# A change to a kernel

A Trainium2 kernel in raw Bass. Each change is traced through the code before it is run; then its result is given, and at the end why.

## The inputs

From the reference program:

~~~python
kernel_name = 'mk_conv_seq_d2_conv_nhwc128_r4_c4fa64'
~~~

The reference program's inputs, by name, type and shape:

~~~text
x: float32 [1, 64, 64, 32]
L0_conv_tm_ln_in_w: float32 [2, 32]
L0_conv_tm_ln_in_b: float32 [2, 32]
L0_conv_tm_ap_w: float32 [2, 32, 32]
L0_conv_tm_ap_b: float32 [2, 32]
L0_conv_tm_ag_w: float32 [2, 32, 32]
L0_conv_tm_ag_b: float32 [2, 32]
L0_conv_tm_bp_w: float32 [2, 32, 32]
L0_conv_tm_bp_b: float32 [2, 32]
L0_conv_tm_bg_w: float32 [2, 32, 32]
L0_conv_tm_bg_b: float32 [2, 32]
L0_conv_tm_g_w: float32 [2, 32, 32]
L0_conv_tm_g_b: float32 [2, 32]
L0_conv_tm_lnout_w: float32 [2, 32]
L0_conv_tm_lnout_b: float32 [2, 32]
L0_conv_tm_zo_w: float32 [2, 32, 32]
L0_conv_tm_zo_b: float32 [2, 32]
L0_conv_ta_ln_w: float32 [2, 32]
L0_conv_ta_ln_b: float32 [2, 32]
L0_conv_ta_q_w: float32 [2, 32, 128]
L0_conv_ta_k_w: float32 [2, 32, 128]
L0_conv_ta_v_w: float32 [2, 32, 128]
L0_conv_ta_b_w: float32 [2, 32, 4]
L0_conv_ta_g_w: float32 [2, 32, 128]
L0_conv_ta_g_b: float32 [2, 128]
L0_conv_ta_o_w: float32 [2, 128, 32]
L0_conv_ta_o_b: float32 [2, 32]
L0_conv_pt_ln_w: float32 [32]
L0_conv_pt_ln_b: float32 [32]
L0_conv_pt_1_w: float32 [32, 128]
L0_conv_pt_1_b: float32 [128]
L0_conv_pt_2_w: float32 [128, 32]
L0_conv_pt_2_b: float32 [32]
L1_conv_w1: float32 [32, 8]
L1_conv_b1: float32 [8]
L1_conv_gamma: float32 [8]
L1_conv_beta: float32 [8]
L1_conv_mean: float32 [8]
L1_conv_var: float32 [8]
L1_conv_w2: float32 [8, 200]
L1_conv_b2: float32 [200]
~~~

## The kernel

This version passes the check below. Parts that the changes do not touch are left out, as marked.

~~~python
from contextlib import ExitStack
import concourse.bass as bass
from concourse import mybir
ALU = mybir.AluOpType
ACT = mybir.ActivationFunctionType
F32 = mybir.dt.float32
F32R = mybir.dt.float32r
AX_X = mybir.AxisListType.X
N = 64
C = 32
GB = 128 // C
RB = N // GB
F = RB * N
HALF = F // 2
HB = RB // 2
H = 4
CH = C // 2
TAPS = 25
KS = 5
PAD = KS // 2
# ... lines 21 to 24 left out
for _s in range(2):
    for _n in ("lnin_w", "lnin_b", "lnout_w", "lnout_b", "zb"):
        VEC[f"tm{_s}_{_n}"] = len(VEC)
    for _n in ("ln_w", "ln_b", "ob"):
# ... lines 29 to 38 stand in the diff
        def sb(name, cols, dt=F32, parts=128):
            return ctx.enter_context(nc.sbuf_tensor(name, [parts, cols], dt))
# ... lines 41 to 47 stand in the diff
                if name.startswith(norm + "_"):
                    return "ln_" + name[len(norm) + 1:], 2 * NORMS.index(norm)
            for kind in ("tm", "ta"):
                if name[:2] == kind and name[2] in "01" and name[3] == "_":
                    return kind + name[3:], int(name[2]) * RAISES.get(name[4:], 2)
            return name, 0
        def sig(name):
            name = shared(name)[0]
            if name not in signals:
                signals[name] = ctx.enter_context(nc.semaphore(name))
            return signals[name]
        def at(name, count):
            return shared(name)[1] + count
        psum = ctx.enter_context(nc.psum_tensor("psum", [128, 8 * HALF], F32))
        bank = [psum[:, i * HALF:(i + 1) * HALF] for i in range(8)]
        z0R = sb("z0R", F)
        z0T = sb("z0T", F)
        vec = sb("vec", NVEC)
# ... lines 66 to 72 stand in the diff
            return vec[:, VEC[name]:VEC[name] + 1]
        def K(name):
            i = CONST.index(name)
            return cst[:, 128 * i:128 * i + 128]
        halfgb = sb("halfgb", 4)
        selr = sb("selr", 128, F32R, parts=2)
        rows = sb("rows", 2 * 512, F32R, parts=2)
# ... lines 80 to 90 stand in the diff
        bhi = sb("bhi", H * N, F32R)
        bst = sb("bst", 2 * H * N, F32R)
# ... lines 93 to 95 left out
        NE = 4
        soft = sb("soft", 8 * HALF)
# ... lines 98 to 113 stand in the diff
        tB = og[:, 2 * F:3 * F]
        upd = og[:, 3 * F:4 * F]
        brow = y[0:16, :]
        z1T = sb("z1T", F)
# ... lines 118 to 125 stand in the diff
        ivw2raw = gth[:, 0:TAPS * 128]
        w2hi = Y[:, 0:TAPS * 128].bitcast(F32R)
        hid = [og[:, i * HALF:(i + 1) * HALF] for i in range(4)]
        xpad = soft[:, 0:PH * PW]
# ... lines 130 to 138 stand in the diff
        def half(buf, ch):
            return buf[:, ch * HALF:(ch + 1) * HALF]
# ... lines 141 to 145 left out
        def window(ch, dr, dn):
            r0 = PAD + HB * ch + dr
            return xpad_v[:, r0:r0 + HB, PAD + dn:PAD + dn + N]
        def rows8(ap):
            return ap.rearrange("p (a b) -> p a b", b=N)
        TILES = 16
# ... lines 152 to 160 stand in the diff
        TAP_ORDER = sorted(range(TAPS), key=lambda p: (p % KS != PAD, p))
        PAIRS = 11
        SUMS = [(2 * i, 2 * i + 1) for i in range(PAIRS)] + [(i,) for i in range(2 * PAIRS, TAPS)]
        def kern_banks(i):
            return psum[:, (2 + 2 * (i % 3)) * HALF:(4 + 2 * (i % 3)) * HALF]
        LN = {
# ... lines 167 to 177 left out
        def _(sp):
            sp.dma_start(z0R[:, :], z_rows).then_inc(sig("in_z0R"), 16)
            sp.dma_start(cst[:, :], consts).then_inc(sig("in_const"), 16)
            sp.dma_start(vec[:, :], vecs).then_inc(sig("in_vec"), 16)
            sp.dma_start(tmw[:, :], tm_w).then_inc(sig("in_tmw"), 16)
            sp.dma_start(z0T[:, :], z_cols).then_inc(sig("in_z0T"), 16)
            def relayout(i, name):
                sp.wait_ge(sig(f"{name}_permuted"), at(f"{name}_permuted", 1))
                sp.dma_start(hop[i][:, :], perm[i][:, :]).then_inc(sig(f"{name}_hop"), 16)
                sp.wait_ge(sig(f"{name}_hop"), at(f"{name}_hop", 16))
                for g in range(GB):
                    sp.dma_start(arrive[i][g * C:(g + 1) * C, :].rearrange("c (s f) -> c s f", s=GB),
                                 hop[i][:, g * RB * RB:(g + 1) * RB * RB].rearrange("(s c) f -> c s f", s=GB),
                                 ).then_inc(sig(f"{name}_arrived"), 16)
# ... lines 192 to 197 stand in the diff
                sp.wait_ge(sig(f"{st}_bias_hop"), at(f"{st}_bias_hop", 16))
                for part in range(2):
# ... lines 200 to 206 stand in the diff
            for ch in range(2):
                sp.wait_ge(sig("inv_result"), at("inv_result", ch + 1))
                sp.dma_start(out[:, ch * HALF:(ch + 1) * HALF], half(res, ch)).then_inc(sig("stored"), 16)
            sp.wait_ge(sig("stored"), at("stored", 32))
        @block.gpsimd
        def _(pool):
            pool.dma_start(selraw[:, :], selrow).then_inc(sig("in_rows"), 16)
            pool.dma_start(rowraw[:, :], tm_rows).then_inc(sig("in_rows"), 16)
            pool.dma_start(qk[:, :], ta_qk).then_inc(sig("in_qk"), 16)
            pool.dma_start(taw[:, :], ta_w).then_inc(sig("in_taw"), 16)
            pool.dma_start(ptw[:, :], pt_w).then_inc(sig("in_ptw"), 16)
            pool.dma_start(ivw1[:, :], inv_w1).then_inc(sig("in_ivw1"), 16)
            pool.dma_start(ivw2raw, inv_w2).then_inc(sig("in_ivw2"), 16)
            def permute(i, name, src, ready):
                pool.wait_ge(sig(ready), at(ready, 2))
                pool.tensor_copy(perm[i][:, :].rearrange("p (g n r) -> p r g n", g=GB, n=RB),
                                 src[:, :].rearrange("p (r g n) -> p r g n", g=GB, n=RB)).then_inc(sig(f"{name}_permuted"), 1)
            def settle(i, name, dst):
                pool.wait_ge(sig(f"{name}_arrived"), at(f"{name}_arrived", 16 * GB))
                pool.tensor_copy(dst[:, :].rearrange("p (r s n) -> p r s n", s=GB, n=RB),
                                 arrive[i][:, :].rearrange("p (s r n) -> p r s n", s=GB, n=RB)).then_inc(sig(f"{name}_settled"), 1)
            permute(0, "z1", z1T, "tm0_z")
# ... lines 229 to 239 stand in the diff
                    if t >= 2:
                        pool.wait_ge(sig(f"{st}_ptrans"), at(f"{st}_ptrans", t - 1))
                    pool.tensor_tensor(
                        PN[t % 2][:, :].rearrange("p (a k) -> p a k", k=N),
# ... lines 244 to 250 stand in the diff
            normalise("ta1")
            pool.wait_ge(sig("ta1_probs"), at("ta1_probs", TILES))
            pool.memset(xpad[:, :], 0.0).then_inc(sig("xpad_zero"), 1)
            for i in range(PAIRS):
                pool.wait_ge(sig("inv_prod"), 2 * i + 2)
                if i >= NSUM:
                    pool.wait_ge(sig("inv_acc"), i - NSUM + 1)
                pool.tensor_tensor(psums[i % NSUM], prod[2 * i % NPROD], prod[(2 * i + 1) % NPROD], ALU.add).then_inc(sig("inv_sum"), 1)
        @block.scalar
        def _(act):
            def layer_norm(name, then_tanh=True):
                src, dst, sset, cb, vb, w, eps = LN[name]
                nc.scalar.preload_act_table_set("natural_log_exp_and_others")
                for ch in range(2):
                    act.wait_ge(sig(f"{name}_centered"), at(f"{name}_centered", ch + 1))
                    nc.scalar.activation(half(sq[sset], ch), bank[cb[ch]][:, :], ACT.Square).then_inc(sig(f"{name}_sq"), 1)
# ... lines 267 to 287 left out
            def tm_rest(st, s):
                for ch in range(2):
                    act.wait_ge(sig(f"{st}_gproj"), at(f"{st}_gproj", ch + 1))
                    act.wait_ge(sig("halfgb"), at("halfgb", 1))
                    nc.scalar.activation(half(th, ch), bank[ch][:, :], ACT.Tanh, bias=halfgb[:, s:s + 1],
                                         scale=0.5).then_inc(sig(f"{st}_gtanh"), 1)
                for b in (0, 2):
                    act.wait_ge(sig(f"{st}_t"), at(f"{st}_t", b + 1))
                    nc.scalar.activation(tP[:, :].rearrange("m (n g c) -> m c g n", g=GB, c=C)[:, 8 * b:8 * b + 8],
                                         bank[4 + b][0:64, :].rearrange("m (c g n) -> m c g n", c=8, g=GB),
                                         ACT.Copy).then_inc(sig(f"{st}_tP_act"), 1)
                act.wait_ge(sig(f"{st}_ttr"), at(f"{st}_ttr", 1))
                nc.scalar.activation(sorted_cols(half(tB, 0)), raw_cols(bank[2][:, :]), ACT.Copy).then_inc(sig(f"{st}_tB_act"), 1)
# ... lines 301 to 307 left out
            def attention(st, s):
                layer_norm(f"{st}_ln")
                for ch in range(2):
# ... lines 311 to 320 stand in the diff
                    src = bank[6 + FILL.index(kind) % 2]
# ... lines 322 to 334 stand in the diff
                        act.wait_ge(sig(f"{st}_shifted"), at(f"{st}_shifted", t + 1))
                        nc.scalar.activation(E_[t % NE], E_[t % NE], ACT.Exp).then_inc(sig(f"{st}_exp"), 1)
                    if t < len(FILL_STEPS):
                        for kind in FILL_STEPS[t]:
                            fill(kind)
                    if t >= LAG_P:
# ... lines 341 to 344 left out
                        nc.scalar.activation(PT[u % 2], bank[2 + u % 2], ACT.Copy).then_inc(sig(f"{st}_PT"), 1)
# ... lines 346 to 362 left out
        def _(dve):
            def layer_norm(name):
                src, dst, sset, cb, vb, w, eps = LN[name]
                for ch in range(2):
                    dve.wait_ge(sig(f"{name}_rstd"), at(f"{name}_rstd", ch + 1))
                    nc.vector.tensor_tensor(half(xn[sset], ch), bank[cb[ch]][:, :], half(rstd[sset], ch),
                                            ALU.mult).then_inc(sig(f"{name}_xn"), 1)
                    dve.wait_ge(sig(f"{name}_xn"), at(f"{name}_xn", ch + 1))
                    nc.vector.tensor_scalar(half(dst, ch), half(xn[sset], ch), V(w + "_w"), V(w + "_b"),
                                            ALU.mult, ALU.add).then_inc(sig(f"{name}_x"), 1)
            dve.wait_ge(sig("in_vec"), at("in_vec", 16))
            nc.vector.tensor_scalar(halfgb[:, :], vec[:, VEC["tm0_gb"]:VEC["tm0_gb"] + 4], 0.5, None, ALU.mult).then_inc(sig("halfgb"), 1)
# ... lines 375 to 377 left out
            dve.wait_ge(sig("rows_hi"), at("rows_hi", 1))
# ... lines 379 to 385 stand in the diff
                    for i2 in range(2):
                        for ch in range(2):
                            src = slice(64 * i2, 64 * i2 + 64)
                            last = nc.vector.scalar_tensor_tensor(
                                ab[64 * ch:64 * ch + 64, (2 * u + i2) * 128:(2 * u + i2 + 1) * 128].rearrange("p (g k) -> p g k", g=GB),
                                abth[src, (u % 2) * 256:(u % 2) * 256 + 256].rearrange("p (g k) -> p g k", g=GB)[:, :, C * ch:C * ch + C], 1.0,
# ... lines 392 to 398 stand in the diff
                for b in (1, 3):
                    dve.wait_ge(sig(f"{st}_t"), at(f"{st}_t", b + 1))
                    nc.vector.tensor_copy(tP[:, :].rearrange("m (n g c) -> m c g n", g=GB, c=C)[:, 8 * b:8 * b + 8],
# ... lines 402 to 407 stand in the diff
                    dve.wait_ge(sig(name), at(name, 1))
                for ch in range(2):
                    dve.wait_ge(sig(f"{st}_zo"), at(f"{st}_zo", ch + 1))
                    nc.vector.scalar_tensor_tensor(half(upd, ch), bank[6 + ch][:, :], V(f"{st}_zb"), half(g, ch),
                                                   ALU.add, ALU.mult).then_inc(sig(f"{st}_upd"), 1)
# ... lines 413 to 462 stand in the diff
                        dve.wait_ge(sig(f"{st}_scores"), at(f"{st}_scores", t + 1))
# ... lines 464 to 467 left out
                        nc.vector.tensor_tensor(E_[t % NE].rearrange("p (a k) -> p a k", k=N), sc,
                                                mx[:, 8 * t:8 * t + 8].unsqueeze(2).broadcast_to([128, 8, N]),
                                                ALU.subtract).then_inc(sig(f"{st}_shifted"), 1)
                    if 1 <= t <= TILES:
                        u = t - 1
                        dve.wait_ge(sig(f"{st}_exp"), at(f"{st}_exp", u + 1))
                        nc.vector.tensor_reduce(rsum[:, 8 * u:8 * u + 8], E_[u % NE].rearrange("p (a k) -> p a k", k=N),
                                                AX_X, ALU.add).then_inc(sig(f"{st}_sum"), 1)
                        dve.wait_ge(sig(f"{st}_sum"), at(f"{st}_sum", u + 1))
                        nc.vector.reciprocal(rinv[:, 8 * u:8 * u + 8], rsum[:, 8 * u:8 * u + 8]).then_inc(sig(f"{st}_rinv"), 1)
                    if t >= LAG_A:
                        u = t - LAG_A
# ... lines 480 to 492 stand in the diff
                    dve.wait_ge(sig(f"{st}_oproj"), at(f"{st}_oproj", ch + 1))
                    nc.vector.scalar_tensor_tensor(half(znew, ch), bank[ch], V(f"{st}_ob"), half(zres, ch),
                                                   ALU.add, ALU.add).then_inc(sig(f"{st}_z"), 1)
# ... lines 496 to 498 left out
            for n in range(1, 8, 2):
# ... lines 500 to 502 left out
                nc.vector.tensor_scalar(hid[n % 4][:, :], bank[4 + n % 4][:, :], V("pt_b1"), 0.0, ALU.add, ALU.max).then_inc(sig("pt_hdve"), 1)
            dve.wait_ge(sig("xpad_zero"), at("xpad_zero", 1))
            for ch in range(2):
                dve.wait_ge(sig("pt_hused"), at("pt_hused", 4 * ch + 4))
                nc.vector.scalar_tensor_tensor(window(ch, 0, 0), rows8(bank[ch][:, :]), V("pt_b2"), rows8(half(z4T, ch)),
                                               ALU.add, ALU.add).then_inc(sig("pt_z"), 1)
# ... lines 509 to 512 left out
                nc.vector.scalar_tensor_tensor(half(zst, ch), half(zhi, ch).bitcast(F32), V("lo_z"), half(zr, ch),
                                               ALU.mult, ALU.add).then_inc(sig("inv_zst"), 1)
            for i, p in enumerate(TAP_ORDER):
# ... lines 516 to 524 left out
                nc.vector.scalar_tensor_tensor(rows8(prod[i % NPROD]), rows8(kern_banks(i)),
                                               vec[:, VEC["b2"] + p:VEC["b2"] + p + 1],
                                               xpad_v[:, p % KS:p % KS + RB, p // KS:p // KS + N],
                                               ALU.add, ALU.mult).then_inc(sig("inv_prod"), 1)
        @block.tensor
        def _(pe):
            mm = nc.tensor.matmul
            def layer_norm(name, waits):
                src, dst, sset, cb, vb, w, eps = LN[name]
                for ch in range(2):
# ... lines 535 to 537 left out
                    mm(o, K("center"), rhs, start=True, stop=True).then_inc(sig(f"{name}_centered"), 1)
                for ch in range(2):
                    pe.wait_ge(sig(f"{name}_sq"), at(f"{name}_sq", ch + 1))
# ... lines 541 to 546 stand in the diff
                pe.wait_ge(sig("in_tmw"), at("in_tmw", 16))
                for u in range(8):
# ... lines 549 to 554 stand in the diff
                       skip_group_check=True).then_inc(sig(f"{st}_abproj"), 1)
            def gate_projection(st, s, src, src_name, waits):
                for ch in range(2):
# ... lines 558 to 560 left out
                    mm(bank[ch][:, :], tmw[:, s * 768 + 512:s * 768 + 640], half(src, ch), start=True, stop=True).then_inc(sig(f"{st}_gproj"), 1)
            def triangle(st, lhs_kind):
                pe.wait_ge(sig(f"{st}_ab"), at(f"{st}_ab", 8))
                for c in range(C):
# ... lines 565 to 567 left out
                    last = mm(bank[4 + c // 8][0:64, (c % 8) * N:(c % 8 + 1) * N].rearrange("p (g r) -> p g r", g=GB),
# ... lines 569 to 571 left out
            def triangle_back(st, s):
                pe.wait_ge(sig(f"{st}_tP_act"), at(f"{st}_tP_act", 2))
                pe.wait_ge(sig(f"{st}_tP_dve"), at(f"{st}_tP_dve", 2))
                for n in range(RB):
                    last = nc.tensor.transpose(bank[2 + n // HB][:, (n % HB) * N:(n % HB + 1) * N],
                                               tP[:, n * 128:(n + 1) * 128], K("ident")[0:64, 0:64])
                    if n % HB == HB - 1:
                        last.then_inc(sig(f"{st}_ttr"), 1)
                layer_norm(f"{st}_lno", ([(f"{st}_tB_act", 1), (f"{st}_gtanh", 2)], [(f"{st}_tB_dve", 1)]))
                for ch in range(2):
                    pe.wait_ge(sig(f"{st}_lno_x"), at(f"{st}_lno_x", ch + 1))
                    mm(bank[6 + ch][:, :], tmw[:, s * 768 + 640:s * 768 + 768], half(y, ch), start=True, stop=True).then_inc(sig(f"{st}_zo"), 1)
            ab_projections("tm0", 0)
            gate_projection("tm0", 0, xg, "tm0_lng_x", ([("tm0_lng_xn", 1)], [("tm0_lng_xn", 2)]))
            triangle("tm0", 0)
            triangle_back("tm0", 0)
# ... lines 588 to 629 stand in the diff
                pe.wait_ge(sig(f"{st}_brow"), at(f"{st}_brow", 2))
                for t in range(TILES + LAG_A):
                    if t < TILES:
# ... lines 633 to 643 stand in the diff
                        last.then_inc(sig(f"{st}_scores"), 1)
                    if t < len(FILL_STEPS):
                        for kind in FILL_STEPS[t]:
                            fill(kind)
                    if LAG_P <= t < TILES + LAG_P:
# ... lines 649 to 652 left out
                        for k in range(4):
                            last = nc.tensor.transpose(bank[2 + u % 2][:, 128 * k:128 * k + 128],
                                                       PN[u % 2][:, 128 * k:128 * k + 128], K("ident"))
                        last.then_inc(sig(f"{st}_ptrans"), 1)
                    if t >= LAG_A:
                        u = t - LAG_A
# ... lines 659 to 674 stand in the diff
                for ch in range(2):
                    for b in range(GB):
# ... lines 677 to 681 left out
                        last = mm(o, wohalf[:, s * C:(s + 1) * C], q, start=True, stop=True, skip_group_check=True)
                    last.then_inc(sig(f"{st}_oproj"), 1)
# ... lines 684 to 688 left out
            for n in range(9):
# ... lines 690 to 697 left out
                if n >= 1:
# ... lines 699 to 701 left out
                    mm(bank[ch][C * g:C * g + C, :], ptw[:, 128:160], hid[u % 4][:, :], start=True, stop=True,
                       skip_group_check=True).then_inc(sig("pt_hused"), 1)
# ... lines 704 to 712 left out
            for j, taps in enumerate(SUMS):
                while kern < min(TAPS, taps[-1] + 1 + AHEAD):
# ... lines 715 to 717 left out
                    for ch in range(2):
                        last = mm(half(kern_banks(kern), ch), w2s[:, p * 128:(p + 1) * 128], half(zst, ch), start=True, stop=True)
# ... lines 720 to 727 left out
                for ch in range(2):
                    last = mm(bank[ch], K("ident"), half(term, ch), start=(j == 0), stop=(j == len(SUMS) - 1))
                last.then_inc(sig("inv_acc"), 1)
def kernel(**inputs):
# ... lines 732 to 738 left out
    def diag(w):
        o = np.zeros((GB, C, GB, w.shape[1]), f4)
        for g in range(GB):
            o[g, :, g] = w
        return o.reshape(128, -1)
    def rep(v):
        return np.tile(v, (GB,) + (1,) * (v.ndim - 1))
    z = a["x"][0]
    vecs = np.zeros((128, NVEC), f4)
    def put(name, v):
        vecs[:, VEC[name]] = v
# ... lines 750 to 760 left out
    for n, k in (("bn_b1", "inv_b1"), ("bn_gamma", "inv_gamma"), ("bn_beta", "inv_beta"), ("bn_mean", "inv_mean"), ("bn_var", "inv_var")):
        put(n, zparts(a[k]))
    put("eps5", 1e-5); put("eps5x16", 16e-5); put("eps3", 1e-3)
# ... lines 764 to 769 stand in the diff
    eye = np.eye(128, dtype=f4)
    mean = diag(np.full((C, C), 1.0 / C, f4))
    pair = (p[:, None] % N == p[None, :] % N).astype(f4)
    bdscale = diag(np.full((C, C), 1.0 / np.sqrt(C), f4))
# ... lines 774 to 776 left out
    for s in range(2):
# ... lines 778 to 780 left out
        tm_w.append(diag(columns({k: a[f"tm_{k}_w"][s] for k in ("ap", "bp", "ag", "bg")})))
        tm_w += [diag(a["tm_g_w"][s]), diag(a["tm_zo_w"][s])]
        row = np.tile(columns({k: a[f"tm_{k}_b"][s] for k in ("ap", "bp", "ag", "bg")}), GB)
# ... lines 784 to 790 stand in the diff
            w = a[k][s].reshape(C, H, C).transpose(2, 1, 0)
            ta_qk.append(np.tile(w[:, :, None, :], (1, 1, GB, 1)).reshape(C, H * 128))
    w2 = a["inv_w2"].reshape(G8, TAPS, G8)
    w2s = np.zeros((GB, 4, G8, TAPS, GB, 4, G8), f4)
# ... lines 795 to 808 left out
    for name, v in arrays.items():
        arrays[name] = np.ascontiguousarray(v)
        args.append(nc.dram_tensor(name, v.shape, F32, kind="ExternalInput").ap())
    args.append(nc.dram_tensor("result", (128, F), F32, kind="ExternalOutput").ap())
# ... lines 813 to 815 left out
~~~

## The check

Each version is built for the chip and then run in the instruction-level simulator with its race detector on. The run must end, and the outputs must be finite and agree with the reference within bounds. A version can fail by a data race, a semaphore race, a deadlock, NaN or inf, wrong values, a read of memory that it has not written, or a refusal by the build. The simulator fills memory that was never written with NaN and refuses most reads of bytes that still belong to an earlier tile.

## Change 1, to the kernel above

~~~diff
--- before.py
+++ after.py
@@ -29,10 +29,11 @@
         VEC[f"ta{_s}_{_n}"] = len(VEC)
 for _n in ("pt_w", "pt_b", "pt_b1", "pt_b2", "bn_b1", "bn_gamma", "bn_beta", "bn_mean", "bn_var",
            "tm0_gb", "tm1_gb", "ta0_gb", "ta1_gb",
-           "eps5", "eps5x16", "eps3", "mask_g0", "mask_g1", "lo_z", "lo_w", "lo_pair", "lo_row"):
+           "eps5", "eps5x16", "eps3", "mask_g0", "mask_g1", "lo_z", "lo_w", "lo_q", "lo_pair", "lo_row"):
     VEC[_n] = len(VEC)
 VEC["b2"] = len(VEC)
 NVEC = VEC["b2"] + TAPS
+TAW = 2 * 128 + GB * H + C
 CONST = ("ident", "center", "mean", "bdscale", "pair")
 def build_program(nc, z_rows, z_cols, vecs, consts, selrow, tm_w, tm_rows, ta_w, ta_qk, pt_w, inv_w1, inv_w2, out):
     with ExitStack() as ctx:
@@ -41,7 +42,7 @@
         signals = {}
         NORMS = ("tm0_ln", "tm0_lng", "tm0_lno", "tm1_ln", "tm1_lno", "ta0_ln", "ta1_ln", "pt_ln")
         RAISES = {"abproj": 8, "abtanh": 8, "ab": 8, "t": 4, "tB_act": 1, "tB_dve": 1, "bhi": 1, "braw": 32, "bias_hop": 16,
-                  "yproj": 8, "y_act": 4, "y_dve": 4, "fill": 16, "fill_act": 16}
+                  "yproj": 4, "fill": 20, "fill_act": 20, "xhi": 1, "xlo": 1, "xstacked": 16 * GB * 4}
         RAISES.update({k: 16 for k in ("scores", "max", "shifted", "exp", "sum", "rinv", "probs", "ptrans", "PT", "av", "og")})
         def shared(name):
             for norm in NORMS:
@@ -66,7 +67,7 @@
         cst = sb("cst", 128 * len(CONST))
         selraw = sb("selraw", 128, parts=2)
         tmw = sb("tmw", 2 * 768)
-        taw = sb("taw", 2 * 688)
+        taw = sb("taw", 2 * TAW)
         ptw = sb("ptw", 160)
         ivw1 = sb("ivw1", 128)
         def V(name):
@@ -80,11 +81,13 @@
         pairr = sb("pairr", 128, F32R)
         wyh = sb("wyh", 2 * H * 128)
         wohalf = sb("wohalf", 2 * C)
+        wvg = sb("wvg", 2 * 256, F32R)
         bnscale = sb("bnscale", 4)
         w2s = sb("w2s", TAPS * 128, F32R)
+        xstack = sb("xstack", GB * F, F32R)
         Y = sb("Y", H * F)
         xbd = sb("xbd", RB * 128)
-        vbd = sb("vbd", RB * GB * 2 * 64)
+        vals = sb("vals", 8 * HALF)
         gth = sb("gth", GB * F)
         og = sb("og", GB * F)
         braw = sb("braw", H * N)
@@ -98,16 +101,16 @@
         E_ = [soft[:, i * HALF:(i + 1) * HALF] for i in range(NE)]
         PN = [soft[:, i * HALF:(i + 1) * HALF] for i in (4, 5)]
         PT = [soft[:, i * HALF:(i + 1) * HALF] for i in (6, 7)]
-        sq = [sb("sq", F), Y[:, 0:F]]
-        logv = [sb("logv", F), Y[:, F:2 * F]]
-        rstd = [sb("rstd", F), Y[:, 2 * F:3 * F]]
-        xn = [sb("xn", F), Y[:, 3 * F:4 * F]]
+        lnroom = sb("lnroom", 4 * F)
+        sq, logv, rstd, xn = [[room[:, i * F:(i + 1) * F] for room in (lnroom, Y)] for i in range(4)]
         x = sb("x", F)
         y = sb("y", F)
         gate = sb("gate", F)
         gateR = sb("gateR", F)
         th = sb("th", F)
         xg = gateR
+        xhi, xlo = th[:, :].bitcast(F32R), gateR[:, :].bitcast(F32R)
+        wvghi = xstack[:, 0:512]
         abth = soft[:, 4 * HALF:5 * HALF]
         ab = xbd
         tP = og[0:64, 0:2 * F]
@@ -118,8 +121,8 @@
         z1R = sb("z1R", F)
         z2R = sb("z2R", F)
         z2T, z4T, z3T = z0R, z0T, z1R
-        perm = [vbd[:, 0:F], vbd[:, F:2 * F], gate]
-        arrive = [vbd[:, 2 * F:3 * F], vbd[:, 3 * F:4 * F], z1T]
+        perm = [vals[:, 0:F], vals[:, F:2 * F], gate]
+        arrive = [vals[:, 2 * F:3 * F], vals[:, 3 * F:4 * F], z1T]
         qk = soft[0:32, 0:2 * 2 * H * 128]
         rowraw = gate[0:2, :]
         rowhi = th[0:2, :].bitcast(F32R)
@@ -130,9 +133,9 @@
         zr = og[:, 2 * F:3 * F]
         zhi = og[:, 3 * F:4 * F].bitcast(F32R)
         zst = sb("zst", F, F32R)
-        NPROD, NSUM = 6, 3
-        prod = [gth[:, i * F:(i + 1) * F] for i in range(4)] + [vbd[:, i * F:(i + 1) * F] for i in range(2)]
-        psums = [vbd[:, i * F:(i + 1) * F] for i in range(2, 2 + NSUM)]
+        NPROD, NSUM = 8, 4
+        prod = [gth[:, i * F:(i + 1) * F] for i in range(4)] + [vals[:, i * F:(i + 1) * F] for i in range(4)]
+        psums = [lnroom[:, i * F:(i + 1) * F] for i in range(NSUM)]
         res = Y[:, 0:F]
         hop = [nc.dram_tensor(f"hop{i}", (128, F), F32, kind="Internal").ap() for i in range(3)]
         bias_hop = [nc.dram_tensor(f"bias_hop{i}", (GB * H, F), F32, kind="Internal").ap() for i in range(2)]
@@ -152,9 +155,9 @@
         LAG_P, LAG_A = 3, 4
         def tile_of(t):
             return t // 8, 2 * (t % 8)
-        YRING = (0, 1, 2, 3, 6, 7)
-        FILL_STEPS = (("v0", "g0"), ("v1", "g2"), ("v2",), ("v3", "g1"), ("v4", "g3"), ("v5",), ("v6", "g4"), ("v7", "g6"),
-                      ("g5",), ("g7",))
+        YBANKS = (2, 3, 6, 7)
+        FILL_STEPS = (("y0",), ("y1",), ("y2", "v0"), ("y3", "g0", "g2"), ("v1",), ("v2",), ("v3",), ("v4", "g1"),
+                      ("v5", "g3"), ("v6",), ("v7", "g4"), ("g6",), ("g5",), ("g7",))
         FILL = [k for step in FILL_STEPS for k in step]
         def filled(kind):
             return FILL.index(kind) + 1
@@ -192,6 +195,12 @@
             relayout(0, "z1")
             relayout(1, "gate1")
             relayout(2, "z2")
+            def stack(st, blocks):
+                for part, src, ready in ((0, xhi, "xhi"), (1, xhi, "xhi"), (2, xlo, "xlo"), (3, xlo, "xlo")):
+                    sp.wait_ge(sig(f"{st}_{ready}"), at(f"{st}_{ready}", 1))
+                    for g in blocks:
+                        sp.dma_start(xstack[part * C:(part + 1) * C, g * F:(g + 1) * F].bitcast(F32),
+                                     src[g * C:(g + 1) * C, :].bitcast(F32)).then_inc(sig(f"{st}_xstacked"), 16)
             def pair_bias(st, s):
                 sp.wait_ge(sig(f"{st}_brow"), at(f"{st}_brow", 2))
                 sp.dma_start(bias_hop[s][:, :], brow).then_inc(sig(f"{st}_bias_hop"), 16)
@@ -200,7 +209,9 @@
                     sp.dma_start(braw[part * N:(part + 1) * N, :].rearrange("q (h k) -> q h k", h=H),
                                  bias_hop[s].rearrange("(h g) (r k) -> (g r) h k", h=H, k=N)).then_inc(sig(f"{st}_braw"), 16)
             pair_bias("ta0", 0)
+            stack("ta0", range(GB))
             pair_bias("ta1", 1)
+            stack("ta1", range(GB))
             sp.wait_ge(sig("pt_z"), at("pt_z", 2))
             sp.dma_start(xpad_v[C:128, 0:PAD, :], xpad_v[0:128 - C, RB:RB + PAD, :]).then_inc(sig("halo"), 16)
             sp.dma_start(xpad_v[0:128 - C, PAD + RB:PH, :], xpad_v[C:128, PAD:2 * PAD, :]).then_inc(sig("halo"), 16)
@@ -229,11 +240,6 @@
             permute(1, "gate1", gate, "tm1_gate")
             settle(0, "z1", z1R)
             settle(1, "gate1", gateR)
-            pool.wait_ge(sig("z1_settled"), at("z1_settled", 1))
-            pool.wait_ge(sig("gate1_settled"), at("gate1_settled", 1))
-            for h2 in range(2):
-                off = vbd[64 * h2:64 * h2 + 64, :].rearrange("p (a h c) -> p a h c", h=2, c=C)[:, :, 1 - h2, :]
-                pool.memset(off, 0.0).then_inc(sig("vbd_zero"), 1)
             def normalise(st):
                 for t in range(TILES):
                     pool.wait_ge(sig(f"{st}_rinv"), at(f"{st}_rinv", t + 1))
@@ -244,7 +250,6 @@
                         E_[t % NE][:, :].rearrange("p (a k) -> p a k", k=N),
                         rinv[:, 8 * t:8 * t + 8].unsqueeze(2).broadcast_to([128, 8, N]), ALU.mult,
                     ).then_inc(sig(f"{st}_probs"), 1)
-            pool.wait_ge(sig("vbd_zero"), 2)
             permute(2, "z2", z2R, "tm1_z")
             settle(2, "z2", z2T)
             normalise("ta0")
@@ -311,10 +316,9 @@
                     act.wait_ge(sig(f"{st}_bproj"), at(f"{st}_bproj", ch + 1))
                     nc.scalar.activation(brow[:, ch * HALF:(ch + 1) * HALF], bank[4 + ch][0:16, :],
                                          ACT.Copy).then_inc(sig(f"{st}_brow"), 1)
-                for n in range(0, 8, 2):
-                    act.wait_ge(sig(f"{st}_yproj"), at(f"{st}_yproj", n + 1))
-                    nc.scalar.activation(Y[:, n * HALF:(n + 1) * HALF], bank[YRING[n % 6]], ACT.Copy).then_inc(sig(f"{st}_y_act"), 1)
-                act.wait_ge(sig("vbd_zero"), at("vbd_zero", 2))
+                for h in (0, 2):
+                    act.wait_ge(sig(f"{st}_yproj"), at(f"{st}_yproj", h + 1))
+                    nc.scalar.activation(Y[:, h * F:h * F + HALF], bank[YBANKS[h]], ACT.Copy).then_inc(sig(f"{st}_y_act"), 1)
                 def fill(kind):
                     n = int(kind[1])
                     act.wait_ge(sig(f"{st}_fill"), at(f"{st}_fill", filled(kind)))
@@ -322,13 +326,10 @@
                     if kind[0] == "g":
                         op = nc.scalar.activation(gth[:, n * HALF:(n + 1) * HALF], src, ACT.Tanh,
                                                   bias=halfgb[:, 2 + s:3 + s], scale=0.5)
+                    elif kind[0] == "y":
+                        op = nc.scalar.activation(Y[:, n * F + HALF:(n + 1) * F], src, ACT.Copy)
                     else:
-                        for i2 in range(2):
-                            for h2 in range(2):
-                                r0 = (2 * n + i2) * GB * 128
-                                op = nc.scalar.activation(
-                                    vbd[64 * h2:64 * h2 + 64, r0:r0 + GB * 128].rearrange("p (a h c) -> p a h c", h=2, c=C)[:, :, h2, :],
-                                    src[64 * i2:64 * i2 + 64, :].rearrange("p (a h c) -> p a h c", h=2, c=C)[:, :, h2, :], ACT.Copy)
+                        op = nc.scalar.activation(vals[:, n * HALF:(n + 1) * HALF], src, ACT.Copy)
                     op.then_inc(sig(f"{st}_fill_act"), 1)
                 for t in range(TILES + LAG_P):
                     if t < TILES:
@@ -379,7 +380,40 @@
             nc.vector.scalar_tensor_tensor(rows[:, :], rowhi.bitcast(F32), V("lo_row")[0:2, :], rowraw[:, :],
                                            ALU.mult, ALU.add).then_inc(sig("rows_ready"), 1)
             layer_norm("tm0_ln")
+            dve.wait_ge(sig("in_const"), at("in_const", 16))
+            nc.vector.tensor_copy(pairr[:, :], K("pair")).then_inc(sig("pair_ready"), 1)
+            for s in range(2):
+                dve.wait_ge(sig("qk_product"), at("qk_product", s + 1))
+                nc.vector.tensor_tensor(wyh[:, s * 512:(s + 1) * 512].rearrange("p (h m) -> p h m", h=H),
+                                        bank[6 + s][:, :].rearrange("p (h m) -> p h m", h=H),
+                                        K("bdscale").unsqueeze(1).broadcast_to([128, H, 128]), ALU.mult).then_inc(sig("wyh_ready"), 1)
             layer_norm("tm0_lng")
+            def involution_weights():
+                dve.wait_ge(sig("in_ivw2"), at("in_ivw2", 16))
+                nc.vector.tensor_copy(w2hi, ivw2raw).then_inc(sig("w2_hi"), 1)
+                dve.wait_ge(sig("w2_hi"), at("w2_hi", 1))
+                nc.vector.scalar_tensor_tensor(w2s[:, :], w2hi.bitcast(F32), V("lo_w"), ivw2raw,
+                                               ALU.mult, ALU.add).then_inc(sig("w2_ready"), 1)
+            def other_weights():
+                dve.wait_ge(sig("in_taw"), at("in_taw", 16))
+                for s in range(2):
+                    nc.vector.tensor_scalar(wohalf[:, s * C:(s + 1) * C], taw[:, s * TAW + 272:s * TAW + 304], 0.5, None,
+                                            ALU.mult).then_inc(sig("wo_ready"), 1)
+                nc.vector.tensor_copy(wvghi.rearrange("p (s m) -> p s m", s=2),
+                                      taw[:, :].rearrange("p (s m) -> p s m", s=2)[:, :, 0:256]).then_inc(sig("wvg_hi"), 1)
+                dve.wait_ge(sig("wvg_hi"), at("wvg_hi", 1))
+                nc.vector.scalar_tensor_tensor(wvg[:, :].rearrange("p (s m) -> p s m", s=2),
+                                               wvghi.bitcast(F32).rearrange("p (s m) -> p s m", s=2), V("lo_q"),
+                                               taw[:, :].rearrange("p (s m) -> p s m", s=2)[:, :, 0:256],
+                                               ALU.mult, ALU.add).then_inc(sig("wvg_ready"), 1)
+                dve.wait_ge(sig("bn_std"), at("bn_std", 1))
+                nc.vector.reciprocal(bnscale[:, 1:2], bnscale[:, 0:1]).then_inc(sig("bn_a"), 1)
+                dve.wait_ge(sig("bn_a"), at("bn_a", 1))
+                nc.vector.tensor_tensor(bnscale[:, 2:3], bnscale[:, 1:2], V("bn_gamma"), ALU.mult).then_inc(sig("bn_b"), 1)
+                nc.vector.tensor_tensor(bnscale[:, 0:1], V("bn_b1"), V("bn_mean"), ALU.subtract).then_inc(sig("bn_b"), 1)
+                dve.wait_ge(sig("bn_b"), at("bn_b", 2))
+                nc.vector.scalar_tensor_tensor(bnscale[:, 3:4], bnscale[:, 0:1], bnscale[:, 2:3], V("bn_beta"),
+                                               ALU.mult, ALU.add).then_inc(sig("bn_ready"), 1)
             def ab_product(st):
                 for u in range(8):
                     dve.wait_ge(sig(f"{st}_abtanh"), at(f"{st}_abtanh", u + 1))
@@ -392,7 +426,7 @@
                                 bank[4 + u % 4][src, :].rearrange("p (g k) -> p g k", g=GB)[:, :, C * ch:C * ch + C],
                                 ALU.add, ALU.mult)
                     last.then_inc(sig(f"{st}_ab"), 1)
-            def tm_rest(st, s, g, zres, znew, others):
+            def tm_rest(st, s, g, zres, znew, others, weights):
                 for ch in range(2):
                     dve.wait_ge(sig(f"{st}_gtanh"), at(f"{st}_gtanh", ch + 1))
                     nc.vector.tensor_scalar(half(gate, ch), half(th, ch), 0.5, 0.5, ALU.mult, ALU.add).then_inc(sig(f"{st}_gate"), 1)
@@ -402,6 +436,7 @@
                                           bank[4 + b][0:64, :].rearrange("m (c g n) -> m c g n", c=8, g=GB)).then_inc(sig(f"{st}_tP_dve"), 1)
                 dve.wait_ge(sig(f"{st}_ttr"), at(f"{st}_ttr", 2))
                 nc.vector.tensor_copy(sorted_cols(half(tB, 1)), raw_cols(bank[3][:, :])).then_inc(sig(f"{st}_tB_dve"), 1)
+                weights()
                 layer_norm(f"{st}_lno")
                 dve.wait_ge(sig(f"{st}_gate"), at(f"{st}_gate", 2))
                 for name in others:
@@ -413,50 +448,30 @@
                     dve.wait_ge(sig(f"{st}_upd"), at(f"{st}_upd", ch + 1))
                     nc.vector.tensor_tensor(half(znew, ch), half(upd, ch), half(zres, ch), ALU.add).then_inc(sig(f"{st}_z"), 1)
             ab_product("tm0")
-            tm_rest("tm0", 0, gate, z0T, z1T, ())
+            tm_rest("tm0", 0, gate, z0T, z1T, (), involution_weights)
             layer_norm("tm1_ln")
             ab_product("tm1")
-            dve.wait_ge(sig("in_const"), at("in_const", 16))
-            nc.vector.tensor_copy(pairr[:, :], K("pair")).then_inc(sig("pair_ready"), 1)
-            for s in range(2):
-                dve.wait_ge(sig("qk_product"), at("qk_product", s + 1))
-                nc.vector.tensor_tensor(wyh[:, s * 512:(s + 1) * 512].rearrange("p (h m) -> p h m", h=H),
-                                        bank[s][:, :].rearrange("p (h m) -> p h m", h=H),
-                                        K("bdscale").unsqueeze(1).broadcast_to([128, H, 128]), ALU.mult).then_inc(sig("wyh_ready"), 1)
-            dve.wait_ge(sig("in_taw"), at("in_taw", 16))
-            for s in range(2):
-                nc.vector.tensor_scalar(wohalf[:, s * C:(s + 1) * C], taw[:, s * 688 + 656:s * 688 + 688], 0.5, None,
-                                        ALU.mult).then_inc(sig("wo_ready"), 1)
-            dve.wait_ge(sig("bn_std"), at("bn_std", 1))
-            nc.vector.reciprocal(bnscale[:, 1:2], bnscale[:, 0:1]).then_inc(sig("bn_a"), 1)
-            dve.wait_ge(sig("bn_a"), at("bn_a", 1))
-            nc.vector.tensor_tensor(bnscale[:, 2:3], bnscale[:, 1:2], V("bn_gamma"), ALU.mult).then_inc(sig("bn_b"), 1)
-            nc.vector.tensor_tensor(bnscale[:, 0:1], V("bn_b1"), V("bn_mean"), ALU.subtract).then_inc(sig("bn_b"), 1)
-            dve.wait_ge(sig("bn_b"), at("bn_b", 2))
-            nc.vector.scalar_tensor_tensor(bnscale[:, 3:4], bnscale[:, 0:1], bnscale[:, 2:3], V("bn_beta"),
-                                           ALU.mult, ALU.add).then_inc(sig("bn_ready"), 1)
-            dve.wait_ge(sig("in_ivw2"), at("in_ivw2", 16))
-            nc.vector.tensor_copy(w2hi, ivw2raw).then_inc(sig("w2_hi"), 1)
-            dve.wait_ge(sig("w2_hi"), at("w2_hi", 1))
-            nc.vector.scalar_tensor_tensor(w2s[:, :], w2hi.bitcast(F32), V("lo_w"), ivw2raw,
-                                           ALU.mult, ALU.add).then_inc(sig("w2_ready"), 1)
-            tm_rest("tm1", 1, gateR, z1R, z2R, ("z1_settled", "gate1_settled"))
+            tm_rest("tm1", 1, gateR, z1R, z2R, ("z1_settled", "gate1_settled"), other_weights)
             def attention(st, s, zres, znew, others):
                 layer_norm(f"{st}_ln")
                 dve.wait_ge(sig(f"{st}_ln_x"), at(f"{st}_ln_x", 2))
+                nc.vector.tensor_copy(xhi, x[:, :]).then_inc(sig(f"{st}_xhi"), 1)
+                dve.wait_ge(sig(f"{st}_xhi"), at(f"{st}_xhi", 1))
+                nc.vector.tensor_tensor(xlo, x[:, :], xhi.bitcast(F32), ALU.subtract).then_inc(sig(f"{st}_xlo"), 1)
                 xb = xbd[:, :].rearrange("p (r a q) -> p r a q", a=2, q=N)
                 for g2 in range(2):
                     nc.vector.tensor_scalar(xb[:, :, g2, :], rows8(x[:, :]), V(f"mask_g{g2}"), None,
                                             ALU.mult).then_inc(sig(f"{st}_xbd"), 1)
-                for n in range(1, 8, 2):
-                    dve.wait_ge(sig(f"{st}_yproj"), at(f"{st}_yproj", n + 1))
-                    nc.vector.tensor_copy(Y[:, n * HALF:(n + 1) * HALF], bank[YRING[n % 6]]).then_inc(sig(f"{st}_y_dve"), 1)
+                for h in (1, 3):
+                    dve.wait_ge(sig(f"{st}_yproj"), at(f"{st}_yproj", h + 1))
+                    nc.vector.tensor_copy(Y[:, h * F:h * F + HALF], bank[YBANKS[h]]).then_inc(sig(f"{st}_y_dve"), 1)
                 dve.wait_ge(sig(f"{st}_braw"), at(f"{st}_braw", 32))
                 nc.vector.tensor_copy(bhi[:, :], braw[:, :]).then_inc(sig(f"{st}_bhi"), 1)
                 dve.wait_ge(sig(f"{st}_bhi"), at(f"{st}_bhi", 1))
                 for again in range(2):
-                    nc.vector.scalar_tensor_tensor(bst[:, again * H * N:(again + 1) * H * N], bhi[:, :].bitcast(F32),
-                                                   V("lo_pair"), braw[:, :], ALU.mult, ALU.add).then_inc(sig(f"{st}_bst"), 1)
+                    nc.vector.scalar_tensor_tensor(bst[:, :].rearrange("p (h a k) -> p h a k", h=H, a=2)[:, :, again, :],
+                                                   bhi[:, :].bitcast(F32).rearrange("p (h k) -> p h k", h=H), V("lo_pair"),
+                                                   braw[:, :].rearrange("p (h k) -> p h k", h=H), ALU.mult, ALU.add).then_inc(sig(f"{st}_bst"), 1)
                 for t in range(TILES + LAG_A):
                     if t < TILES:
                         sc = bank[t % 2].rearrange("p (a k) -> p a k", k=N)
@@ -480,13 +495,15 @@
                         gp, r = tile_of(u)
                         dve.wait_ge(sig(f"{st}_fill_act"), at(f"{st}_fill_act", filled(f"g{2 * (2 * gp + 1) + r // HB}")))
                         dve.wait_ge(sig(f"{st}_av"), at(f"{st}_av", u + 1))
-                        pos = slice(r * N, (r + 2) * N)
                         pair = slice(2 * gp, 2 * gp + 2)
-                        nc.vector.scalar_tensor_tensor(
-                            og[:, :].rearrange("p (g f) -> p g f", g=GB)[:, pair, pos],
-                            gth[:, :].rearrange("p (g f) -> p g f", g=GB)[:, pair, pos], 1.0,
-                            bank[4 + u % 2][:, 0:256].rearrange("p (g f) -> p g f", g=2),
-                            ALU.add, ALU.mult).then_inc(sig(f"{st}_og"), 1)
+                        for i2 in range(2):
+                            pos = slice((r + i2) * N, (r + i2 + 1) * N)
+                            last = nc.vector.scalar_tensor_tensor(
+                                og[:, :].rearrange("p (g f) -> p g f", g=GB)[:, pair, pos],
+                                gth[:, :].rearrange("p (g f) -> p g f", g=GB)[:, pair, pos], 1.0,
+                                bank[4 + i2][:, 0:128].rearrange("p (g f) -> p g f", g=2),
+                                ALU.add, ALU.mult)
+                        last.then_inc(sig(f"{st}_og"), 1)
                 for name in others:
                     dve.wait_ge(sig(name), at(name, 1))
                 for ch in range(2):
@@ -541,6 +558,12 @@
                     mm(bank[vb[ch]][:, :], K("mean"), half(sq[sset], ch), start=True, stop=True).then_inc(sig(f"{name}_var"), 1)
             pe.wait_ge(sig("in_const"), at("in_const", 16))
             layer_norm("tm0_ln", ([("in_z0R", 16)], []))
+            pe.wait_ge(sig("in_qk"), at("in_qk", 16))
+            for s in range(2):
+                for h in range(H):
+                    q0 = s * 1024 + h * 128
+                    last = mm(bank[6 + s][:, h * 128:(h + 1) * 128], qk[:, q0:q0 + 128], qk[:, q0 + 512:q0 + 640], start=True, stop=True)
+                last.then_inc(sig("qk_product"), 1)
             layer_norm("tm0_lng", ([("in_z0T", 16), ("tm0_ln_xn", 1), ("tm0_ln_logv", 2)], [("tm0_ln_xn", 2)]))
             def ab_projections(st, s):
                 pe.wait_ge(sig("rows_ready"), at("rows_ready", 2))
@@ -549,6 +572,8 @@
                     pe.wait_ge(sig(f"{st}_ln_x"), at(f"{st}_ln_x", 1 + u // 4))
                     if u >= 4:
                         pe.wait_ge(sig(f"{st}_ab"), at(f"{st}_ab", u - 3))
+                    elif u >= 2 and s == 0:
+                        pe.wait_ge(sig("wyh_ready"), at("wyh_ready", u - 1))
                     b = bank[4 + u % 4]
                     mm(b, selr[:, :], rows[:, s * 512:(s + 1) * 512], start=True, stop=False, skip_group_check=True)
                     mm(b, x[:, 2 * u * N:(2 * u + 2) * N], tmw[:, s * 768:s * 768 + 512], start=False, stop=True,
@@ -588,42 +613,39 @@
             layer_norm("tm1_ln", ([("tm0_z", 1), ("tm0_lno_xn", 1)], [("tm0_z", 2), ("tm0_lno_xn", 2)]))
             gate_projection("tm1", 1, x, "tm1_ln_x", ([("tm1_ln_xn", 1)], [("tm1_ln_xn", 2)]))
             ab_projections("tm1", 1)
-            pe.wait_ge(sig("in_qk"), at("in_qk", 16))
-            pe.wait_ge(sig("tm1_gtanh"), at("tm1_gtanh", 2))
-            for s in range(2):
-                for h in range(H):
-                    q0 = s * 1024 + h * 128
-                    last = mm(bank[s][:, h * 128:(h + 1) * 128], qk[:, q0:q0 + 128], qk[:, q0 + 512:q0 + 640], start=True, stop=True)
-                last.then_inc(sig("qk_product"), 1)
             triangle("tm1", 1)
-            pe.wait_ge(sig("wyh_ready"), at("wyh_ready", 2))
             triangle_back("tm1", 1)
             def attention(st, s, swap, ln_waits):
-                w0 = s * 688
+                w0 = s * TAW
                 layer_norm(f"{st}_ln", ln_waits)
                 pe.wait_ge(sig("in_taw"), at("in_taw", 16))
                 for ch in range(2):
                     pe.wait_ge(sig(f"{st}_ln_x"), at(f"{st}_ln_x", ch + 1))
-                    mm(bank[4 + ch][0:16, :], taw[:, w0 + 640:w0 + 656], half(x, ch), start=True, stop=True).then_inc(sig(f"{st}_bproj"), 1)
-                for n in range(8):
-                    if n >= 6:
-                        pe.wait_ge(sig(f"{st}_y_act"), at(f"{st}_y_act", 1))
-                        pe.wait_ge(sig(f"{st}_y_dve"), at(f"{st}_y_dve", n - 6))
-                    mm(bank[YRING[n % 6]], wyh[:, s * 512 + (n // 2) * 128:s * 512 + (n // 2 + 1) * 128], half(x, n % 2),
-                       start=True, stop=True).then_inc(sig(f"{st}_yproj"), 1)
+                    mm(bank[4 + ch][0:16, :], taw[:, w0 + 256:w0 + 272], half(x, ch), start=True, stop=True).then_inc(sig(f"{st}_bproj"), 1)
+                def keys(b, h, ch):
+                    return mm(b, wyh[:, s * 512 + h * 128:s * 512 + (h + 1) * 128], half(x, ch), start=True, stop=True)
+                for h in range(H):
+                    keys(bank[YBANKS[h]], h, 0).then_inc(sig(f"{st}_yproj"), 1)
                 def fill(kind):
                     m, n = FILL.index(kind), int(kind[1])
                     if m >= 2:
                         pe.wait_ge(sig(f"{st}_fill_act"), at(f"{st}_fill_act", m - 1))
                     b = bank[6 + m % 2]
+                    if kind[0] == "y":
+                        last = keys(b, n, 1)
+                    else:
+                        pe.wait_ge(sig("wvg_ready"), at("wvg_ready", 1))
+                        pe.wait_ge(sig(f"{st}_xstacked"), at(f"{st}_xstacked", 16 * GB * 4))
                     if kind[0] == "v":
-                        mm(b, x[:, 2 * n * N:(2 * n + 2) * N], taw[:, w0:w0 + 512], start=True, stop=True).then_inc(sig(f"{st}_fill"), 1)
-                    else:
-                        g, ch = n // 2, n % 2
-                        mm(b, taw[C * g:C * g + C, w0 + 512:w0 + 640], half(x, ch)[C * g:C * g + C, :],
-                           start=True, stop=True).then_inc(sig(f"{st}_fill"), 1)
-                pe.wait_ge(sig(f"{st}_y_act"), at(f"{st}_y_act", 4))
-                pe.wait_ge(sig(f"{st}_y_dve"), at(f"{st}_y_dve", 4))
+                        for g in range(GB):
+                            x0 = g * F + 2 * n * N
+                            last = mm(b[:, 128 * g:128 * g + 128], xstack[:, x0:x0 + 128], wvg[:, s * 256:s * 256 + 128],
+                                      start=True, stop=True)
+                    elif kind[0] == "g":
+                        last = mm(b, wvg[:, s * 256 + 128:s * 256 + 256], xstack[:, n * HALF:(n + 1) * HALF], start=True, stop=True)
+                    last.then_inc(sig(f"{st}_fill"), 1)
+                pe.wait_ge(sig(f"{st}_y_act"), at(f"{st}_y_act", 2))
+                pe.wait_ge(sig(f"{st}_y_dve"), at(f"{st}_y_dve", 2))
                 pe.wait_ge(sig(f"{st}_xbd"), at(f"{st}_xbd", 2))
                 pe.wait_ge(sig(f"{st}_bst"), at(f"{st}_bst", 2))
                 pe.wait_ge(sig("pair_ready"), at("pair_ready", 1))
@@ -633,11 +655,13 @@
                         gp, r0 = tile_of(t)
                         if t >= 2:
                             pe.wait_ge(sig(f"{st}_shifted"), at(f"{st}_shifted", t - 1))
+                        if t == 4:
+                            pe.wait_ge(sig(f"{st}_fill_act"), at(f"{st}_fill_act", filled("y3")))
                         b = bank[t % 2]
                         mm(b, pairr[:, :], bst[:, :], start=True, stop=False, skip_group_check=True)
                         for i2 in range(2):
                             r = r0 + i2
-                            last = mm(b[:, 256 * i2:256 * i2 + 256].rearrange("p (h k) -> p h k", h=H),
+                            last = mm(b.rearrange("p (h a k) -> p h a k", h=H, a=2)[:, :, i2, :],
                                       xbd[64 * gp:64 * gp + 64, r * 128:(r + 1) * 128],
                                       Y[64 * gp:64 * gp + 64, :].rearrange("p (h f) -> p h f", h=H)[:, :, r * N:(r + 1) * N],
                                       start=False, stop=True, skip_group_check=True)
@@ -659,16 +683,16 @@
                         gp, r0 = tile_of(u)
                         pe.wait_ge(sig(f"{st}_PT"), at(f"{st}_PT", u + 1))
                         pe.wait_ge(sig(f"{st}_fill_act"), at(f"{st}_fill_act", filled(f"v{u % 8}")))
-                        if u >= 2:
-                            pe.wait_ge(sig(f"{st}_og"), at(f"{st}_og", u - 1))
+                        if u >= 1:
+                            pe.wait_ge(sig(f"{st}_og"), at(f"{st}_og", u))
                         for i2 in range(2):
                             for g2 in range(2):
-                                for hp in range(2):
-                                    v0 = (((r0 + i2) * GB + 2 * gp + g2) * 2 + hp) * 64
-                                    p0 = (i2 * 2 + hp) * 128 + g2 * 64
-                                    o0 = (g2 * 2 + i2) * 64
-                                    last = mm(bank[4 + u % 2][64 * hp:64 * hp + 64, o0:o0 + 64], vbd[:, v0:v0 + 64],
-                                              PT[u % 2][:, p0:p0 + 64], start=True, stop=True, skip_group_check=True)
+                                for h in range(H):
+                                    v0 = ((u % 8) * GB + 2 * gp + g2) * 128 + h * C
+                                    p0 = h * 128 + g2 * 64
+                                    o0 = g2 * 64
+                                    last = mm(bank[4 + i2][C * h:C * h + C, o0:o0 + 64], vals[64 * i2:64 * i2 + 64, v0:v0 + C],
+                                              PT[u % 2][64 * i2:64 * i2 + 64, p0:p0 + 64], start=True, stop=True, skip_group_check=True)
                         last.then_inc(sig(f"{st}_av"), 1)
                 pe.wait_ge(sig("wo_ready"), at("wo_ready", 2))
                 pe.wait_ge(sig(f"{st}_og"), at(f"{st}_og", TILES))
@@ -764,6 +788,7 @@
     put("mask_g0", (p // C) % 2 == 0); put("mask_g1", (p // C) % 2 == 1)
     put("lo_z", -1.0 * ((p // G8) % 4 >= 2))
     put("lo_w", -1.0 * ((p // G8) % 2 == 1))
+    put("lo_q", -1.0 * ((p // C) % 2 == 1))
     put("lo_pair", -1.0 * (p >= N))
     put("lo_row", -1.0 * (p % 2 == 1))
     vecs[:, VEC["b2"]:VEC["b2"] + TAPS] = np.tile(a["inv_b2"].reshape(TAPS, G8).T, (128 // G8, 1))
@@ -784,7 +809,7 @@
         tm_rows.append(np.stack([row, row]))
     ta_w, ta_qk = [], []
     for s in range(2):
-        ta_w.append(diag(a["ta_v_w"][s]))
+        ta_w.append(rep(a["ta_v_w"][s]))
         pair_w = diag(a["ta_b_w"][s]).reshape(128, GB, H).transpose(0, 2, 1).reshape(128, GB * H)
         ta_w += [rep(a["ta_g_w"][s]), pair_w, a["ta_o_w"][s]]
         for k in ("ta_k_w", "ta_q_w"):
~~~

### Trace

1. Hunks in order.
- Vectors: adds `lo_q`; `TAW` = 256+16+32 = 304.
- `RAISES`: `yproj` 4, fills 20, `xhi`/`xlo` 1, `xstacked` 256; `y_act`/`y_dve` fall to the default 2.
- Buffers: `taw` shrinks; `wvg`, `xstack`, `lnroom` are added; `vbd` (8192 columns) becomes `vals` (4096). `xhi` aliases `th`, `xlo` aliases `gateR`, `wvghi` aliases `xstack`. `perm`, `arrive`, `prod`, `psums` are re-placed.
- `YBANKS` (2,3,6,7) and new `FILL_STEPS`.
- SP: `stack`. Pool: the zeroing and its waits are removed.
- ACT: fewer early Y copies, y fills, plain `vals` fills.
- DVE: weight preparation moved into three places; xhi/xlo; `bst` order; og in two ops.
- PE: qk product moved to banks 6/7; keys, fills, score layout and AV changed.
- Host: `lo_q`, and `rep` for the v weights.

2. Space. `xstack` adds 16384 B and `wvg` 2048; `vals` saves 16384, `taw` 2*384*4 = 3072; `vec` adds 4. Use falls. `arrive[1]` ends at 4F = 4096, the width of `vals`.

3. Weight offsets. `ta_w` per stage is v 128, g 128, pair 16, o 32, so `w0 + 256:w0 + 272` and `s * TAW + 272:s * TAW + 304` match. `wvg` rows of parts 0 and 2 have `lo_q` 0 and hold rounded w; parts 1 and 3 hold w minus its high part. `xstack` parts are hi, hi, lo, lo. The four products sum to (xhi+xlo)(whi+wlo). Values agree.

4. `xstacked`: 4 parts times 4 blocks times 16 = 256. PE waits for `16 * GB * 4`, the full total, so partial DMA completions cannot satisfy it. ta1 has base 256, and its DMAs wait for the ta1 `xhi`, which follows all ta0 fills.

5. Can xhi or xlo overwrite live data? `gateR` is last read by the DVE tm1 upd, before z and the ta0 norm. `th` is read by the DVE gate ops, and DVE waits for their `gate` count of 2 before the tm1 upd. For ta1, the ta0 DMA reads end before `xstacked`, PE fills wait for that, and DVE waits `fill_act` before og. Closed. `wvghi` is read by the `wvg` op; many waits later DVE signals `xhi`, and only then does SP write `xstack`. The Trainium skill (VectorE) warns that DRAIN is no visibility fence; the reader here is followed by semaphore-waited DVE work through the whole norm.

6. The removed Pool waits guarded z1/gate1 in the old `vbd`. After the z1/gate1 staging, `vals` is first written by ACT at v0 in ta0. DVE waits `z1_settled` and `gate1_settled` before tm1_z, which precedes ta0. Closed.

7. qk product. PE writes banks 6 and 7 after tm0_ln; `qk` is `soft` columns 0..2047 and `abth` starts at 2048, so there is no overlap. ab u=2 (bank 6) waits `wyh_ready` 1, u=3 (bank 7) waits 2; u=0,1 use banks 4,5. DVE waits for the product between the two norms, and PE issues it before lng, so there is no cycle. Could tm0_ln's variance banks be 6/7? The bank tuples in `LN` are left out. The gate projection into banks 0,1 waits for lng_xn, which fits centred banks 0,1; the variance banks are not shown.

8. `involution_weights` writes `w2hi` = Y columns 0..3199 after `tB_dve` is raised. PE may then centre lno and ACT may write `sq[sset]`. Should lno use set 1, that is Y and a race. The `sset` values are left out. The second room was evidently needed where lng overlaps ln; lng's Y reads end before the ab product. This stays open but unsupported by a printed line. `ivw2raw` in `gth` is read before the first gth fill.

9. Keys. h = 0..3 go to banks 2,3,6,7; ACT empties 2 and 6, DVE 3 and 7, two signals each. PE waits both at 2 before the loop, so fill m=0 into bank 6 and m=1 into bank 7 are safe. Early keys cover rows 0..7; tiles t=0..3 use rows 0..7. At t=4 (rows 8,9) PE waits `filled("y3")` = 5. ACT runs y3 at t=3 after exp 3, whose scores PE issued before its t=3 fills. No cycle.

10. Fill count: 4+8+8 = 20. In the t=3 trip, g2 is m=6 and waits `fill_act` 5, produced by ACT at t=3. v uses: v0 is filled at step 2 and used at t=4, v3 step 6 and t=7, v7 step 10 and t=11. g uses: g2 step 3 for t=4, g3 step 8 for t=8, g6 step 11 for t=12, g7 step 13 for t=16. At t=8 PE fills g3 before AV, and DVE shifts tile 8 before its og wait, so ACT reaches the fill. The chain holds.

11. Layout. Scores columns are now (h, i2, k); `bst` is written (h, a, k) for a=0,1, matching. Transposing chunk h gives partitions 64*i2+k and columns (g2,q); AV uses `p0 = h * 128 + g2 * 64`. v fill n puts partition 64*i2+k and column 512n+128g+32h+c; AV's `v0` = ((u%8)*4+2gp+g2)*128+32h is the same. For u=15: gp=1, u%8=7, g2=1 gives 31*128, plus 96 and 32 wide = 4096, the end of `vals`.

12. PSUM of AV. The Trainium skill (PSUM) says two row tiles must not write one bank × quadrant together. i2=0 reads partitions 0..63 and writes bank 4; i2=1 reads 64..127 and writes bank 5. Each bank has one row tile. Reuse waits `og` u; for u=1 that is 1, raised by the second DVE op, with the first ahead of it in the strict FIFO. Outputs at partitions 32h with M=32 are legal column tiles. `start=True` clears bits only, and no open group shares the bank.

13. g fill n reads `xstack` columns 512n = g*F + ch*512, matching `gth`'s n. og reads 128 columns as (g2, 64) with pos one row; correct for i2=0,1.

14. Legality of `stack`. Both sides are bitcast to F32, so HWDGE does no cast, which the Trainium skill (DMA) reserves to SWDGE. The F32R matmul then reads DMA-written bytes; these were rounded by DVE. Whether the builder demands a rounding producer is not shown, and the Trainium skill does not say. Partitions move by dim 0 only.

15. Ending. `prod` has 8 slots (gth 4F, vals 4F), `psums` 4 in `lnroom`. Pool's first sum waits `inv_prod` 2, after all norms. The Pool loop waits `inv_acc` i-3 for i>=4, the right ring distance. The DVE and PE ring waits are left out; they presumably follow `NPROD`.

16. No printed line gives a fault. The open places are lno's scratch set against `w2hi` (a race), the variance banks against qk (a race), and the F32R DMA (a build refusal). The riskiest visible access is `xstack` rewritten by DMA, closed by PE's wait for 256 and the DVE `fill_act` wait. The forecast is a pass.

Verdict before the run: it passes the check (chance of passing: 75 in 100).

### Result

The version passed the check.

## Why change 1 passed

A near version failed with a data race:

~~~text
PsumBankConflict: PSUM bank conflict (core 0): PE WRITE(psum) and the earlier PE WRITE(psum) both use PSUM bank 4, partitions 0-31, and nothing orders them: the earlier instruction is PE instruction #216 and engine PE is only synchronized with PE instructions through #200. PSUM collision: two Tensor Engine matmuls from different row tiles (stationary operands at SBUF partitions 0 and 64, tiling mode 64x32) write the same PSUM bank quadrant (partitions 0-31 and 0-31) without ordering. The PE array runs different row tiles of one tiling mode concurrently; on trn2 this is NRT error 1004 (PSUM_COLLISION) at 4 or more fp32 columns per matmul and silently wrong sums at 1-2 columns.
[cut]
~~~

From that version to this one:

~~~diff
--- before.py
+++ after.py
@@ -496,11 +496,13 @@
                         dve.wait_ge(sig(f"{st}_fill_act"), at(f"{st}_fill_act", filled(f"g{2 * (2 * gp + 1) + r // HB}")))
                         dve.wait_ge(sig(f"{st}_av"), at(f"{st}_av", u + 1))
-                        pos = slice(r * N, (r + 2) * N)
                         pair = slice(2 * gp, 2 * gp + 2)
-                        nc.vector.scalar_tensor_tensor(
-                            og[:, :].rearrange("p (g f) -> p g f", g=GB)[:, pair, pos],
-                            gth[:, :].rearrange("p (g f) -> p g f", g=GB)[:, pair, pos], 1.0,
-                            bank[4 + u % 2][:, 0:256].rearrange("p (g f) -> p g f", g=2),
-                            ALU.add, ALU.mult).then_inc(sig(f"{st}_og"), 1)
+                        for i2 in range(2):
+                            pos = slice((r + i2) * N, (r + i2 + 1) * N)
+                            last = nc.vector.scalar_tensor_tensor(
+                                og[:, :].rearrange("p (g f) -> p g f", g=GB)[:, pair, pos],
+                                gth[:, :].rearrange("p (g f) -> p g f", g=GB)[:, pair, pos], 1.0,
+                                bank[4 + i2][:, 0:128].rearrange("p (g f) -> p g f", g=2),
+                                ALU.add, ALU.mult)
+                        last.then_inc(sig(f"{st}_og"), 1)
                 for name in others:
                     dve.wait_ge(sig(name), at(name, 1))
@@ -682,6 +684,6 @@
                         pe.wait_ge(sig(f"{st}_PT"), at(f"{st}_PT", u + 1))
                         pe.wait_ge(sig(f"{st}_fill_act"), at(f"{st}_fill_act", filled(f"v{u % 8}")))
-                        if u >= 2:
-                            pe.wait_ge(sig(f"{st}_og"), at(f"{st}_og", u - 1))
+                        if u >= 1:
+                            pe.wait_ge(sig(f"{st}_og"), at(f"{st}_og", u))
                         for i2 in range(2):
                             for g2 in range(2):
@@ -689,6 +691,6 @@
                                     v0 = ((u % 8) * GB + 2 * gp + g2) * 128 + h * C
                                     p0 = h * 128 + g2 * 64
-                                    o0 = (g2 * 2 + i2) * 64
-                                    last = mm(bank[4 + u % 2][C * h:C * h + C, o0:o0 + 64], vals[64 * i2:64 * i2 + 64, v0:v0 + C],
+                                    o0 = g2 * 64
+                                    last = mm(bank[4 + i2][C * h:C * h + C, o0:o0 + 64], vals[64 * i2:64 * i2 + 64, v0:v0 + C],
                                               PT[u % 2][64 * i2:64 * i2 + 64, p0:p0 + 64], start=True, stop=True, skip_group_check=True)
                         last.then_inc(sig(f"{st}_av"), 1)
~~~

The place most easily broken is the new AV product. The old form contracted all 128 partitions against a zero-padded `vbd`. The new one slices `vals[64 * i2:64 * i2 + 64, ...]`, so its matmuls start at partitions 0 and 64 and form two row tiles.

The near version sent both to `bank[4 + u % 2][C * h:C * h + C, o0:o0 + 64]`, separated only by columns through `o0 = (g2 * 2 + i2) * 64`. Its message names PE writes from row tiles 0 and 64, mode 64x32, both in bank 4 on partitions 0-31. Those facts fit `i2` = 0 and 1 at `h` = 0 of an even `u`; this is the likely pair, since the message quotes no line.

The deciding rule, from the message and the Trainium skill's PSUM page, is that different row tiles of one tiling mode may not write one bank × quadrant at once; separate columns do not help.

Here `bank[4 + i2]` gives bank 4 only row tile 0 and bank 5 only row tile 64. Each tile `u` now uses both banks, so reuse comes one tile sooner. `pe.wait_ge(sig(f"{st}_og"), at(f"{st}_og", u))` for `u >= 1` covers that: the count is raised by the second of the two DVE reads, and VectorE is strict FIFO.

The trace in hindsight. The forecast was right. Step 12 decided it: it names the row-tile rule, gives each bank one row tile and checks the `og` wait at `u` = 1. The near run confirms that this hazard was real, although step 16 ranked the `xstack` rewrite as the riskiest access.

Steps 7 and 8 rested on the left-out `LN` tuples. Step 15 guessed at left-out ring waits ("presumably"), and step 14 left the F32R producer question open. The pass settles all of these for this build and the simulator only; nothing was run on a chip.

To carry over. When a full-height contraction is split into matmuls whose operands start at different partitions, check that no two row tiles of one tiling mode write the same PSUM bank and quadrant unordered, even in disjoint columns. If the split changes which banks a tile uses, recount the wait that guards their reuse.
